# A change to a kernel

A Trainium2 kernel in Tile for eight cores. Each change is traced through the code before it is run; then its result is given, and at the end why.

## The inputs

From the reference program:

~~~python
kernel_name = 'mk_flamingo_gated_d1_seqx_r8_244991'
~~~

The reference program's inputs, by name, type and shape, before any split over the cores:

~~~text
x: bfloat16 [2, 512, 128]
ctx_768: bfloat16 [2, 154, 96]
g_xattn: bfloat16 [1]
g_ffn: bfloat16 [1]
L0_xattn_Wq: bfloat16 [128, 128]
L0_xattn_bq: bfloat16 [128]
L0_xattn_Wk: bfloat16 [96, 128]
L0_xattn_bk: bfloat16 [128]
L0_xattn_Wv: bfloat16 [96, 128]
L0_xattn_bv: bfloat16 [128]
L0_xattn_Wo: bfloat16 [128, 128]
L0_xattn_bo: bfloat16 [128]
L0_ffn_gate_w: bfloat16 [128, 8]
L0_ffn_w1: bfloat16 [8, 128, 512]
L0_ffn_b1: bfloat16 [8, 512]
L0_ffn_w2: bfloat16 [8, 512, 128]
L0_ffn_b2: bfloat16 [8, 128]
~~~

## The kernel

This version passes the check below.

~~~python
from concourse import mybir
BF = mybir.dt.bfloat16
F16 = mybir.dt.float16
F32 = mybir.dt.float32
AF = mybir.ActivationFunctionType
OP = mybir.AluOpType
AX = mybir.AxisListType
ET = mybir.EngineType
def input_shard_spec():
    return {
        "x": ("core_a", ("core_b", "hbm"), None),
        "ctx_768": ("core_a", None, None),
    }
def kernel(tc, ins, outs):
    nc = tc.nc
    out = outs[0]
    pe, dve, act, pool, sp = nc.tensor, nc.vector, nc.scalar, nc.gpsimd, nc.sync
    with tc.sbuf_pool(name="sb", bufs=1) as sb, tc.psum_pool(name="ps", bufs=1) as ps:
        def S(shape, dt, name):
            return sb.tile(shape, dt, name=name)
        def P(shape, dt, name, bank):
            return ps.tile(shape, dt, name=name, offset=bank * 2048)
        ident = S([128, 128], BF, "ident")
        onesb = S([128, 128], BF, "onesb")
        cmat = S([128, 128], BF, "cmat")
        x_s = S([128, 128], BF, "x_s")
        c_s = S([77, 192], BF, "c_s")
        wk = S([97, 128], BF, "wk")
        wv = S([97, 128], BF, "wv")
        wq = S([128, 128], BF, "wq")
        wo = S([128, 128], BF, "wo")
        bq = S([128, 128], BF, "bq")
        tie = S([128, 8], BF, "tie")
        bo = S([128, 1], BF, "bo")
        gw = S([128, 8], BF, "gw")
        g2 = S([128, 2], BF, "g2")
        w1 = S([128, 8, 512], BF, "w1")
        w2 = S([128, 8, 4, 128], BF, "w2")
        b1z = S([128, 512], BF, "b1z")
        b2z = S([128, 128], BF, "b2z")
        eps = S([128, 1], F32, "eps")
        cT = S([97, 256], BF, "cT")
        Vm = S([128, 4, 160], F16, "Vm")
        Vr = S([128, 4, 32], F16, "Vr")
        OM = S([128, 160], F16, "OM")
        OR = S([128, 32], F16, "OR")
        ohP = S([128, 4, 32], F16, "ohP")
        mask = S([128, 4], F32, "mask")
        mr = S([128, 4], F32, "mr")
        mrd = S([128, 32], F32, "mrd")
        mh = S([128, 16], F32, "mh")
        mhb = S([128, 32], BF, "mhb")
        sq2 = S([128, 2, 160], BF, "sq2")
        kc = S([128, 160], F16, "kc")
        n2 = S([32, 2], F32, "n2")
        bad = S([128, 1], BF, "bad")
        fl = S([1, 1], mybir.dt.int32, "fl")
        w1_d = ins["L0_ffn_w1"].rearrange("e d h -> d e h")
        w2_d = ins["L0_ffn_w2"].rearrange("e (p c) d -> p e (c d)", c=4)
        Km = [S([128, 128], F16, f"Km{j}") for j in range(4)]
        Pm = [S([128, 4, 128], BF, f"Pm{j}") for j in range(5)]
        sc = float(8 ** -0.5)
        M = S([128, 264], F16, "M")
        KR = S([128, 16, 32], F16, "KR")
        with tc.manual_schedule(engines={ET.PE, ET.Activation, ET.DVE, ET.Pool, ET.SP}):
            act.preload_act_table_set("natural_log_exp_and_others")
            dve.memset(onesb[:], 1.0)
            dve.memset(bq[:], 0.0)
            sp.dma_start(out=x_s[:], in_=ins["x"][0, :, :])
            sp.dma_start(out=wq[:], in_=ins["L0_xattn_Wq"][:, :])
            sp.dma_start(out=c_s[:], in_=ins["ctx_768"][0, :, :].rearrange("(p t) d -> p (t d)", t=2))
            sp.dma_start(out=wk[0:96, :], in_=ins["L0_xattn_Wk"][:, :])
            sp.dma_start(out=wk[96:97, :], in_=ins["L0_xattn_bk"][:].unsqueeze(0))
            sp.dma_start(out=g2[:, 0:1], in_=ins["g_xattn"][:].unsqueeze(0).to_broadcast([128, 1]))
            sp.dma_start(out=g2[:, 1:2], in_=ins["g_ffn"][:].unsqueeze(0).to_broadcast([128, 1]))
            sp.dma_start(out=wv[0:96, :], in_=ins["L0_xattn_Wv"][:, :])
            sp.dma_start(out=wo[:], in_=ins["L0_xattn_Wo"][:, :])
            pool.affine_select(ident[:], onesb[:], pattern=[[-1, 128]], compare_op=OP.is_equal, fill=0.0, base=0, channel_multiplier=1)
            pool.dma_start(out=bq[0:1, :], in_=ins["L0_xattn_bq"][:].unsqueeze(0))
            pool.dma_start(out=wv[96:97, :], in_=ins["L0_xattn_bv"][:].unsqueeze(0))
            pool.dma_start(out=gw[:], in_=ins["L0_ffn_gate_w"][:, :])
            pool.dma_start(out=bo[:], in_=ins["L0_xattn_bo"][:].unsqueeze(1))
            pool.memset(b1z[:], -1e30)
            for e in range(8):
                pool.memset(tie[:, e : e + 1], -e * 2.0**-31)
            for i in range(2):
                e = slice(4 * i, 4 * i + 4)
                sp.dma_start(out=w1[:, e, :], in_=w1_d[:, e, :])
                sp.dma_start(out=w2[:, e, :, :].rearrange("p e c d -> p e (c d)"), in_=w2_d[:, e, :])
            b1_d = ins["L0_ffn_b1"].rearrange("(i t) h -> t i h", t=2)
            for t in range(2):
                sp.dma_start(out=b1z[t : t + 103 : 34, :], in_=b1_d[t, :, :])
            dve.memset(eps[:], 1e-5)
            dve.memset(mhb[:], 0.0)
            dve.memset(sq2[:, 1, 128:160], 0.0)
            dve.memset(bad[:], 0.0)
            dve.memset(cT[:], 0.0)
            dve.memset(cT[96:97, 0:128], 1.0)
            dve.memset(cT[96:97, 128:256].rearrange("p (g k) -> p g k", g=4)[:, :, 0:26], 1.0)
            dve.memset(Vm[:], 0.0)
            dve.memset(OM[:], 0.0)
            dve.memset(OM[:].rearrange("p (j f) -> p j f", f=40)[:, :, 0:8], 1.0)
            dve.tensor_reduce(mask[:], ident[:].rearrange("p (q j d) -> p j q d", q=4, j=4), AX.XY, OP.add)
            dve.memset(OR[:], 0.0)
            for g in range(4):
                dve.memset(OR[32 * g : 32 * g + 26, 8 * g : 8 * g + 8], 1.0)
            dve.memset(b2z[:], 0.0)
            dve.memset(ohP[:], 0.0)
            act.activation(cmat[:], ident[:], AF.Copy, bias=-1.0 / 128)
            act.activation(M[:, 0:128], ident[:], AF.Copy, bias=-1.0 / 128)
            act.activation(M[:, 136:264], ident[:], AF.Copy)
            def dummy(k, t):
                for _ in range(k):
                    pe.matmul(t, lhsT=onesb[:], rhs=onesb[:])
            def dummy_halves(k, t):
                for i in range(2 * k):
                    c = slice(64 * (i % 2), 64 * (i % 2) + 64)
                    pe.matmul(t[:, c], lhsT=onesb[:], rhs=onesb[:, c])
            p_R = P([128, 4, 128], F32, "p_R", 4)
            p_d = p_R[:, 0, :]
            dummy_halves(16, p_d)
            p_xT = P([128, 128], BF, "p_xT", 0)
            pe.transpose(p_xT[:], x_s[:], ident[:])
            st1 = S([128, 6], F32, "st1")
            ag1 = S([128, 2], F32, "ag1")
            dve.bn_stats(st1[:], x_s[:])
            dve.bn_aggr(ag1[:], st1[:])
            dve.tensor_reduce(mh[:], ident[:].rearrange("p (h d) -> p h d", h=16), AX.X, OP.add)
            xT = S([128, 128], BF, "xT")
            act.activation(xT[:], p_xT[:], AF.Copy)
            p_cs = P([128, 128], F32, "p_cs", 3)
            dummy_halves(2, p_d)
            pe.matmul(p_cs[:], lhsT=onesb[:], rhs=wq[:])
            ln1 = S([128, 1], F32, "ln1")
            rs1 = S([128, 1], F32, "rs1")
            act.activation(ln1[:], ag1[:, 1:2], AF.Ln, bias=eps[:])
            csm = S([128, 128], F32, "csm")
            dve.tensor_tensor(csm[:], p_cs[:], ag1[:, 0:1].to_broadcast([128, 128]), OP.mult)
            dve.tensor_reduce(mr[:], ident[:].rearrange("p (r k) -> p r k", r=4), AX.X, OP.add)
            act.activation(rs1[:], ln1[:], AF.Exp, scale=-0.5)
            p_XW = P([128, 128], F32, "p_XW", 2)
            dummy_halves(1, p_d)
            pe.matmul(p_XW[:], lhsT=xT[:], rhs=wq[:])
            p_cT = P([96, 160], BF, "p_cT", 1)
            pe.transpose(p_cT[:, 0:77], c_s[:, 0:96], ident[0:77, 0:77])
            pe.transpose(p_cT[:, 80:157], c_s[:, 96:192], ident[0:77, 0:77])
            XW = S([128, 128], F16, "XW")
            dve.tensor_tensor(XW[:], p_XW[:], csm[:], OP.subtract)
            dg1 = S([128, 128], F16, "dg1")
            dve.tensor_scalar(dg1[:], ident[:], rs1[:], None, OP.mult)
            dve.tensor_copy(mrd[:].rearrange("p (r d) -> p r d", r=4), mr[:].unsqueeze(2).to_broadcast([128, 4, 8]))
            dve.tensor_copy(mhb[:, 0:16], mh[:])
            ga = S([128, 2], F32, "ga")
            gsn = S([128, 2], F32, "gsn")
            gt = S([128, 2], F32, "gt")
            ge = S([128, 2], F32, "ge")
            gd = S([128, 2], F32, "gd")
            gr = S([128, 2], F32, "gr")
            gn = S([128, 2], F32, "gn")
            cTv = p_cT[:].rearrange("p (t k) -> p t k", t=2)
            act.activation(cT[0:96, 0:128].rearrange("p (t k) -> p t k", t=2), cTv[:, :, 0:64], AF.Copy)
            act.activation(
                cT[0:96, 128:256].rearrange("p (g k) -> p g k", g=4)[:, :, 0:26].rearrange("p g (t k) -> p g t k", t=2),
                cTv[:, :, 64:77].unsqueeze(1).to_broadcast([96, 4, 2, 13]),
                AF.Copy,
            )
            p_Q = P([128, 128], F32, "p_Q", 5)
            p_K = P([128, 160], F32, "p_K", 7)
            p_V = P([128, 256], F32, "p_V", 6)
            dummy_halves(5, p_d)
            pe.matmul(p_K[:, 0:128], lhsT=wk[:], rhs=cT[:, 0:128], skip_group_check=True)
            pe.matmul(p_K[:, 128:160], lhsT=wk[:], rhs=cT[:, 128:160], skip_group_check=True)
            pe.matmul(p_Q[:], lhsT=bq[:], rhs=onesb[:], start=True, stop=False)
            pe.matmul(p_Q[:], lhsT=XW[:], rhs=dg1[:], start=False, stop=True)
            QT = S([128, 128], F16, "QT")
            act.activation(QT[:], p_Q[:], AF.Copy)
            def keys(j):
                dve.scalar_tensor_tensor(Km[j][:], p_K[:, 0:128], 1.0, mask[:, j : j + 1].to_broadcast([128, 128]), OP.mult, OP.mult)
            keys(0)
            keys(1)
            dve.scalar_tensor_tensor(ga[:], g2[:], -1.0, g2[:], OP.mult, OP.max)
            dve.tensor_scalar(gsn[:], g2[:], 0.0, 2.0, OP.is_ge, OP.mult)
            act.activation(ge[:], ga[:], AF.Exp, scale=-2.0)
            p_S = P([128, 4, 512], F32, "p_S", 0)
            def scores(j0):
                for j in (j0, j0 + 1):
                    for q in range(4):
                        s = slice(32 * q, 32 * q + 32)
                        pe.matmul(p_S[:, q, 128 * j : 128 * j + 128], lhsT=Km[j][s, 0:128], rhs=QT[s, :])
            p_Z = P([128, 128], F32, "p_Z", 6)
            def exp(j):
                if j < 4:
                    act.activation(Pm[j][:], p_S[:, :, 128 * j : 128 * j + 128], AF.Exp, scale=sc)
                else:
                    act.activation(Pm[4][:], p_R[:], AF.Exp, scale=sc)
            def values(j):
                if j < 4:
                    kw = dict(start=j == 0, stop=j == 3, skip_group_check=True)
                    for q in range(4):
                        s = slice(32 * q, 32 * q + 32)
                        pe.matmul(p_Z[s, :], lhsT=OM[:, 32 * j : 32 * j + 32], rhs=Pm[j][:, q, :], **kw)
                    for q in range(4):
                        s = slice(32 * q, 32 * q + 32)
                        pe.matmul(p_O[s, :], lhsT=Vm[:, q, 32 * j : 32 * j + 32], rhs=Pm[j][:, q, :], **kw)
                else:
                    kw = dict(start=False, stop=False, skip_group_check=True)
                    for c in range(4):
                        s = slice(32 * c, 32 * c + 32)
                        pe.matmul(p_Z[s, :], lhsT=OR[:], rhs=Pm[4][:, c, :], **kw)
                    for c in range(4):
                        s = slice(32 * c, 32 * c + 32)
                        pe.matmul(p_O[s, :], lhsT=Vr[:, c, :], rhs=Pm[4][:, c, :], **kw)
            woT = S([128, 128], BF, "woT")
            WoM = S([128, 264], F16, "WoM")
            bog = S([128, 128], F16, "bog")
            Mlo = S([128, 8], BF, "Mlo")
            WoMlo = S([128, 8], BF, "WoMlo")
            dummy(3, p_d)
            scores(0)
            pe.matmul(p_V[:, 0:128], lhsT=cT[:, 0:128], rhs=wv[:], skip_group_check=True)
            pe.matmul(p_V[:, 128:256], lhsT=cT[:, 128:256], rhs=wv[:], skip_group_check=True)
            dummy(5, p_Q[:])
            exp(0)
            dve.tensor_copy(kc[:], p_K[:])
            for j in (2, 3):
                pool.tensor_tensor(Km[j][:], kc[:, 0:128], mask[:, j : j + 1].to_broadcast([128, 128]), OP.mult)
            pool.tensor_tensor(sq2[:, 1, 0:128], QT[:], QT[:], OP.mult)
            dve.scalar_tensor_tensor(
                KR[:],
                p_K[:, 128:160].unsqueeze(1).to_broadcast([128, 16, 32]),
                1.0,
                mh[:].unsqueeze(2).to_broadcast([128, 16, 32]),
                OP.mult,
                OP.mult,
            )
            dve.tensor_copy(
                Vm[:].rearrange("p q (j f) -> p q j f", f=40)[:, :, :, 0:8],
                p_V[:, 0:128].rearrange("p (q j d) -> p q j d", q=4, j=4),
            )
            dve.scalar_tensor_tensor(
                Vr[:],
                p_V[:, 128:256].rearrange("p (c f) -> p c f", c=4),
                1.0,
                mrd[:].unsqueeze(1).to_broadcast([128, 4, 32]),
                OP.mult,
                OP.mult,
            )
            dve.tensor_tensor(sq2[:, 0, :], kc[:], kc[:], OP.mult)
            for c in range(4):
                pe.matmul(p_R[:, c, :], lhsT=KR[:, 4 * c : 4 * c + 4, :], rhs=QT[:])
            exp(1)
            p_oT = P([128, 136], F32, "p_oT", 7)
            pe.matmul(p_oT[:, 0:128], lhsT=wo[:], rhs=ident[:], skip_group_check=True)
            pe.matmul(p_oT[:, 128:136], lhsT=cmat[:], rhs=gw[:], skip_group_check=True)
            dummy(4, p_Q[:])
            scores(2)
            p_O = P([128, 128], F32, "p_O", 5)
            values(0)
            exp(4)
            exp(2)
            dve.tensor_copy(woT[:], p_oT[:, 0:128])
            dve.tensor_scalar(M[:, 128:136], p_oT[:, 128:136], 0.5, None, OP.mult)
            dve.tensor_scalar(gd[:], ge[:], 1.0, None, OP.add)
            dve.tensor_scalar(gn[:], ge[:], -1.0, 1.0, OP.mult, OP.add)
            dve.scalar_tensor_tensor(Mlo[:], p_oT[:, 128:136], 0.5, M[:, 128:136], OP.mult, OP.subtract)
            dve.reciprocal(gr[:], gd[:])
            dve.scalar_tensor_tensor(gn[:], gsn[:], -1.0, gn[:], OP.add, OP.mult)
            dve.tensor_tensor(gt[:], gn[:], gr[:], OP.mult)
            values(1)
            pool.tensor_tensor(bog[:], bo[:].to_broadcast([128, 128]), gt[:, 0:1].to_broadcast([128, 128]), OP.mult)
            pool.dma_start(out=b2z[0:8, :], in_=ins["L0_ffn_b2"][:, :])
            values(4)
            p_n2 = P([32, 320], F32, "p_n2", 4)
            pe.matmul(p_n2[:], lhsT=mhb[:], rhs=sq2[:].rearrange("p t k -> p (t k)"))
            dve.tensor_reduce(n2[:], p_n2[:].rearrange("p (t k) -> p t k", t=2), AX.X, OP.max)
            dve.tensor_scalar(bad[0:32, :], n2[:, 0:1], n2[:, 1:2], 32768.0, OP.mult, OP.is_ge)
            p_wm = P([128, 264], F32, "p_wm", 7)
            pe.matmul(p_wm[:], lhsT=woT[:], rhs=M[:], start=True, stop=False, skip_group_check=True)
            pe.matmul(p_wm[:, 128:136], lhsT=woT[:], rhs=Mlo[:], start=False, stop=True, skip_group_check=True)
            dve.tensor_scalar(WoM[:], p_wm[:], gt[:, 0:1], None, OP.mult)
            exp(3)
            values(2)
            values(3)
            p_f = P([128, 1], F32, "p_f", 1)
            pe.matmul(p_f[:], lhsT=onesb[:], rhs=bad[:])
            dve.tensor_copy(fl[:], p_f[0:1, :])
            dve.scalar_tensor_tensor(WoMlo[:], p_wm[:, 128:136], gt[:, 0:1], WoM[:, 128:136], OP.mult, OP.subtract)
            p_C = P([128, 128], F32, "p_C", 7)
            p_X = P([128, 136], F32, "p_X", 4)
            p_CT = P([128, 128], F32, "p_CT", 0)
            kw = dict(start=False, stop=False, skip_group_check=True)
            pe.matmul(p_CT[:], lhsT=M[:, 0:128], rhs=xT[:], start=True, stop=False)
            pe.matmul(p_CT[:], lhsT=M[:, 0:128], rhs=bog[:], start=False, stop=False)
            pe.matmul(p_X[:], lhsT=xT[:], rhs=M[:, 128:264], start=True, stop=False, skip_group_check=True)
            pe.matmul(p_X[:], lhsT=bog[:], rhs=M[:, 128:264], **kw)
            pe.matmul(p_X[:, 0:8], lhsT=xT[:], rhs=Mlo[:], **kw)
            pe.matmul(p_X[:, 0:8], lhsT=onesb[:], rhs=tie[:], **kw)
            pe.matmul(p_X[:, 0:8], lhsT=bog[:], rhs=Mlo[:], **kw)
            pe.matmul(p_C[:], lhsT=xT[:], rhs=M[:, 0:128], start=True, stop=False, skip_group_check=True)
            pe.matmul(p_C[:], lhsT=bog[:], rhs=M[:, 0:128], **kw)
            p_d = P([128, 128], F32, "p_dd", 3)[:]
            lnZ = S([128, 128], F32, "lnZ")
            rZ = S([128, 128], F32, "rZ")
            oT = S([128, 128], F16, "oT")
            act.activation(lnZ[:], p_Z[:], AF.Ln)
            act.activation(rZ[:], lnZ[:], AF.Exp, scale=-1.0)
            dve.tensor_tensor(oT[:], p_O[:], rZ[:], OP.mult)
            lim = 10000.0 / sc
            def guarded():
                ma = S([128, 4], F32, "ma")
                mb = S([128, 4], F32, "mb")
                sK = S([128, 512], F32, "sK")
                rK = S([128, 128], F32, "rK")
                mq = S([128, 4, 32], BF, "mq")
                Of = S([128, 128], F32, "Of")
                Zl = S([128, 128], F32, "Zl")
                Zr = S([128, 128], F32, "Zr")
                for q in range(4):
                    s = slice(32 * q, 32 * q + 32)
                    p_a = P([128, 512], F32, f"p_a{q}", 1)
                    p_b = P([128, 512], F32, f"p_b{q}", 2)
                    p_c = P([128, 384], F32, f"p_c{q}", 3)
                    for j in range(4):
                        c = slice(128 * j, 128 * j + 128)
                        pe.matmul(p_a[:, c], lhsT=Km[j][s, :], rhs=QT[s, :], skip_group_check=True)
                        pe.matmul(p_b[:, c], lhsT=QT[s, :], rhs=Km[j][s, :], skip_group_check=True)
                    kr = KR[:, 4 * q : 4 * q + 4, :]
                    pe.matmul(p_c[:, 0:128], lhsT=QT[:], rhs=kr, skip_group_check=True)
                    pe.matmul(p_c[:, 128:256], lhsT=kr, rhs=QT[:], skip_group_check=True)
                    dve.tensor_reduce(ma[:], p_b[:].rearrange("p (j k) -> p j k", j=4), AX.X, OP.max)
                    dve.tensor_reduce(mb[:], p_c[:, 0:128].rearrange("p (j k) -> p j k", j=4)[:, :, 0:26], AX.X, OP.max)
                    dve.tensor_scalar(sK[:], p_a[:], lim, -lim, OP.min, OP.max)
                    dve.tensor_scalar(rK[:], p_c[:, 128:256], lim, -lim, OP.min, OP.max)
                    dve.tensor_tensor(ma[:], ma[:], mb[:], OP.max)
                    dve.tensor_scalar(mq[:], ma[:].unsqueeze(2).to_broadcast([128, 4, 32]), lim, -lim, OP.min, OP.max)
                    for j in range(4):
                        pe.matmul(p_b[:, 128 * j : 128 * j + 128], lhsT=mq[:, j, 0:1].to_broadcast([128, 128]), rhs=ident[:], skip_group_check=True)
                    pe.matmul(p_c[:, 256:384], lhsT=mq[:].rearrange("p j k -> p (j k)"), rhs=ident[:], skip_group_check=True)
                    for a, m in ((sK[:], p_b[:]), (rK[:], p_c[:, 256:384])):
                        dve.tensor_tensor(a, a, m, OP.subtract)
                        dve.tensor_scalar(a, a, 100.0, None, OP.min)
                    for j in range(4):
                        act.activation(Pm[j][:, q, :], sK[:, 128 * j : 128 * j + 128], AF.Exp, scale=sc)
                    act.activation(Pm[4][:, q, :], rK[:], AF.Exp, scale=sc)
                for j in (0, 4, 1, 2, 3):
                    values(j)
                act.activation(Zl[:], p_Z[:], AF.Ln)
                act.activation(Zr[:], Zl[:], AF.Exp, scale=-1.0)
                act.activation(Of[:], p_O[:], AF.Copy)
                pool.tensor_tensor(oT[:], Of[:], Zr[:], OP.mult)
            flag = nc.values_load(fl[0:1, 0:1], engines=[ET.PE, ET.Activation, ET.DVE, ET.Pool], skip_runtime_bounds_check_because="only compared with zero")
            with tc.If(flag != 0, preferred_fallthrough_block=False):
                guarded()
            p_h = [P([128, 4, 128], F32, f"p_h{i}", i) for i in range(1, 4)]
            p_d = p_h[2][:, 0, :]
            pe.matmul(p_C[:], lhsT=oT[:], rhs=WoM[:, 0:128], start=False, stop=True, skip_group_check=True)
            pe.matmul(p_X[:], lhsT=oT[:], rhs=WoM[:, 128:264], **kw)
            pe.matmul(p_X[:, 0:8], lhsT=oT[:], rhs=WoMlo[:], start=False, stop=True, skip_group_check=True)
            pe.matmul(p_CT[:], lhsT=WoM[:, 0:128], rhs=oT[:], start=False, stop=True)
            dummy(9, p_d)
            sq = S([128, 128], F32, "sq")
            ssq = S([128, 1], F32, "ssq")
            ln2 = S([128, 1], F32, "ln2")
            rs2 = S([128, 1], F32, "rs2")
            rs2h = S([128, 1], F16, "rs2h")
            dmA = [S([128, 128], BF, f"dmA{t}") for t in range(2)]
            mx = S([128, 1], F32, "mx")
            mx2 = S([128, 2], F32, "mx2")
            mA = S([128, 2], F32, "mA")
            x1T = S([128, 128], F16, "x1T")
            ohT = S([128, 128], F16, "ohT")
            xnT = [S([128, 128], F16, f"xnT{t}") for t in range(2)]
            act.activation(sq[:], p_C[:], AF.Square, accum_out=ssq[:])
            dve.tensor_reduce(mx[:], p_X[:, 0:8], AX.X, OP.max)
            dve.tensor_reduce(mx2[:], p_X[:, 0:8].rearrange("p (i t) -> p t i", t=2), AX.X, OP.max)
            dve.tensor_tensor(mA[:], mx2[:], mx[:].to_broadcast([128, 2]), OP.is_equal)
            dve.tensor_tensor(
                ohP[:, :, 0:8],
                p_X[:, 0:8].unsqueeze(1).to_broadcast([128, 4, 8]),
                mx[:].unsqueeze(2).to_broadcast([128, 4, 8]),
                OP.is_equal,
            )
            for t in range(2):
                (dve, pool)[t].tensor_tensor(dmA[t][:], ident[:], mA[:, t : t + 1].to_broadcast([128, 128]), OP.mult)
            p_oh = P([128, 128], F32, "p_oh", 6)
            pe.matmul(p_oh[:], lhsT=ohP[:].rearrange("p g e -> p (g e)"), rhs=ident[:])
            dve.tensor_copy(ohT[:], p_oh[:])
            act.activation(ln2[:], ssq[:], AF.Ln, scale=1.0 / 128, bias=eps[:])
            act.activation(x1T[:], p_CT[:], AF.Copy)
            act.activation(rs2h[:], ln2[:], AF.Exp, scale=-0.5)
            p_h.insert(0, P([128, 4, 128], F32, "p_h0", 0))
            act.preload_act_table_set("gelu_and_others")
            p_n = [P([128, 128], F32, f"p_n{t}", (5, 7)[t]) for t in range(2)]
            for t in range(2):
                pe.matmul(p_n[t][:], lhsT=rs2h[:].to_broadcast([128, 128]), rhs=dmA[t][:])
            for t in range(2):
                dve.tensor_tensor(xnT[t][:], p_n[t][:], x1T[:], OP.mult)
            b1v = b1z[:].rearrange("p (m c) -> p m c", c=4)
            for c in range(4):
                for i in range(4):
                    s = slice(32 * i, 32 * i + 8)
                    pe.matmul(p_h[i][:, c, :], lhsT=b1v[s, :, c], rhs=ohT[s, :], start=c == 0, stop=False, skip_group_check=True)
            td = S([128, 8], F32, "td")
            tr = S([128, 8], F32, "tr")
            te = S([128, 8], F32, "te")
            ts = S([128, 1], F32, "ts")
            tw = S([128, 1], F32, "tw")
            sg = S([128, 1], F32, "sg")
            gAB = S([128, 2], F32, "gAB")
            x1r = S([128, 128], F32, "x1r")
            dve.tensor_copy(x1r[:], p_X[:, 8:136])
            hx = S([128, 1], F32, "hx")
            th = S([128, 8], F32, "th")
            dve.tensor_copy(rs2[:], rs2h[:])
            dve.scalar_tensor_tensor(hx[:], mx[:], -1.0, rs2[:], OP.mult, OP.mult)
            def router():
                act.activation(th[:], p_X[:, 0:8], AF.Tanh, scale=rs2[:], bias=hx[:])
                dve.tensor_scalar(td[:], th[:], -1.0, 1.0, OP.mult, OP.add)
                dve.reciprocal(tr[:], td[:])
                dve.scalar_tensor_tensor(te[:], th[:], 1.0, tr[:], OP.add, OP.mult)
                dve.tensor_reduce(ts[:], te[:], AX.X, OP.add)
                dve.reciprocal(tw[:], ts[:])
                dve.tensor_tensor(sg[:], tw[:], gt[:, 1:2], OP.mult)
                dve.tensor_scalar(gAB[:], mA[:], sg[:], None, OP.mult)
            p_B = P([128, 128], F32, "p_B", 7)
            base = S([128, 128], F32, "base")
            h = []
            for i in range(4):
                for t in range(2):
                    w1v = w1[:, 2 * i + t, :].rearrange("p (m c) -> p m c", c=4)
                    for c in range(4):
                        pe.matmul(p_h[i][:, c, :], lhsT=w1v[:, :, c], rhs=xnT[t][:], start=False, stop=t == 1 and c == 3, skip_group_check=True)
                hi = S([128, 4, 128], BF, f"h{i}")
                act.activation(hi[:], p_h[i][:], AF.Gelu)
                h.append(hi)
                if i == 0:
                    router()
            pe.matmul(p_B[:], lhsT=ohT[:], rhs=b2z[:])
            dve.scalar_tensor_tensor(base[:], p_B[:], sg[:], x1r[:], OP.mult, OP.add)
            p_Y = [P([128, 128], F32, f"p_Y{t}", (5, 6)[t]) for t in range(2)]
            for i, t in ((0, 0), (0, 1), (1, 0), (1, 1), (2, 0), (3, 0), (2, 1), (3, 1)):
                for c in range(4):
                    pe.matmul(p_Y[t][:], lhsT=h[i][:, c, :], rhs=w2[:, 2 * i + t, c, :], start=i == 0 and c == 0, stop=i == 3 and c == 3)
            accA = S([128, 128], F32, "accA")
            acc = S([128, 128], BF, "mine")
            dve.scalar_tensor_tensor(accA[:], p_Y[0][:], gAB[:, 0:1], base[:], OP.mult, OP.add)
            dve.scalar_tensor_tensor(acc[:], p_Y[1][:], gAB[:, 1:2], accA[:], OP.mult, OP.add)
        every = S([128, 1024], BF, "every")
        with tc.collective(replica_groups=[list(range(8))], shared_outs=[every[:]], sems=1) as cc:
            (recv,) = cc.sems
            cc.remote_dma_broadcast_einops(every[:], acc[:], remote_sem=recv, repeat="R (p f) d -> S (R p) (f d)", sizes={"f": 8})
            cc.wait_inc(recv, 16, acquire=[every[:]])
        nc.sync.dma_start(out=out[:, :, :].flatten().rearrange("(p f) -> p f", p=128), in_=every[:])
~~~

## The check

Each version is built for the chip and then run in the instruction-level simulator with its race detector on. The run must end, and the outputs must be finite and agree with the reference within bounds. A version can fail by a data race, a semaphore race, a deadlock, NaN or inf, wrong values, a read of memory that it has not written, or a refusal by the build. The simulator fills memory that was never written with NaN and refuses most reads of bytes that still belong to an earlier tile. Tile gives a tile its slot at its first write; tiles of one tag take their slots in the order in which the code first writes them, while other ready work may be reordered; a deadlock over slots is found when the kernel is built.

## Change 1, to the kernel above

~~~diff
--- before.py
+++ after.py
@@ -83,13 +83,13 @@
             pool.memset(b1z[:], -1e30)
             for e in range(8):
                 pool.memset(tie[:, e : e + 1], -e * 2.0**-31)
+            b1_d = ins["L0_ffn_b1"].rearrange("(i t) h -> t i h", t=2)
+            for t in range(2):
+                sp.dma_start(out=b1z[t : t + 103 : 34, :], in_=b1_d[t, :, :])
             for i in range(2):
                 e = slice(4 * i, 4 * i + 4)
                 sp.dma_start(out=w1[:, e, :], in_=w1_d[:, e, :])
                 sp.dma_start(out=w2[:, e, :, :].rearrange("p e c d -> p e (c d)"), in_=w2_d[:, e, :])
-            b1_d = ins["L0_ffn_b1"].rearrange("(i t) h -> t i h", t=2)
-            for t in range(2):
-                sp.dma_start(out=b1z[t : t + 103 : 34, :], in_=b1_d[t, :, :])
             dve.memset(eps[:], 1e-5)
             dve.memset(mhb[:], 0.0)
             dve.memset(sq2[:, 1, 128:160], 0.0)
@@ -179,7 +179,7 @@
             keys(0)
             keys(1)
             dve.scalar_tensor_tensor(ga[:], g2[:], -1.0, g2[:], OP.mult, OP.max)
-            dve.tensor_scalar(gsn[:], g2[:], 0.0, 2.0, OP.is_ge, OP.mult)
+            dve.tensor_scalar(gsn[:], g2[:], 0.0, -0.5, OP.is_ge, OP.add)
             act.activation(ge[:], ga[:], AF.Exp, scale=-2.0)
             p_S = P([128, 4, 512], F32, "p_S", 0)
             def scores(j0):
@@ -225,6 +225,10 @@
             for j in (2, 3):
                 pool.tensor_tensor(Km[j][:], kc[:, 0:128], mask[:, j : j + 1].to_broadcast([128, 128]), OP.mult)
             pool.tensor_tensor(sq2[:, 1, 0:128], QT[:], QT[:], OP.mult)
+            pool.tensor_scalar(gn[:], gr[:], 4.0, -2.0, OP.mult, OP.add)
+            pool.tensor_tensor(gt[:], gn[:], gsn[:], OP.mult)
+            pool.tensor_tensor(bog[:], bo[:].to_broadcast([128, 128]), gt[:, 0:1].to_broadcast([128, 128]), OP.mult)
+            pool.dma_start(out=b2z[0:8, :], in_=ins["L0_ffn_b2"][:, :])
             dve.scalar_tensor_tensor(
                 KR[:],
                 p_K[:, 128:160].unsqueeze(1).to_broadcast([128, 16, 32]),
@@ -245,60 +249,41 @@
                 OP.mult,
                 OP.mult,
             )
+            dve.tensor_scalar(gd[:], ge[:], 1.0, None, OP.add)
+            dve.reciprocal(gr[:], gd[:])
             dve.tensor_tensor(sq2[:, 0, :], kc[:], kc[:], OP.mult)
             for c in range(4):
                 pe.matmul(p_R[:, c, :], lhsT=KR[:, 4 * c : 4 * c + 4, :], rhs=QT[:])
             exp(1)
-            p_oT = P([128, 136], F32, "p_oT", 7)
+            p_oT = P([128, 456], F32, "p_oT", 7)
             pe.matmul(p_oT[:, 0:128], lhsT=wo[:], rhs=ident[:], skip_group_check=True)
             pe.matmul(p_oT[:, 128:136], lhsT=cmat[:], rhs=gw[:], skip_group_check=True)
             dummy(4, p_Q[:])
             scores(2)
+            pe.matmul(p_oT[0:32, 136:456], lhsT=mhb[:], rhs=sq2[:].rearrange("p t k -> p (t k)"), skip_group_check=True)
             p_O = P([128, 128], F32, "p_O", 5)
             values(0)
             exp(4)
             exp(2)
+            dve.tensor_reduce(n2[:], p_oT[0:32, 136:456].rearrange("p (t k) -> p t k", t=2), AX.X, OP.max)
             dve.tensor_copy(woT[:], p_oT[:, 0:128])
+            dve.tensor_scalar(bad[0:32, :], n2[:, 0:1], n2[:, 1:2], 32768.0, OP.mult, OP.is_ge)
             dve.tensor_scalar(M[:, 128:136], p_oT[:, 128:136], 0.5, None, OP.mult)
-            dve.tensor_scalar(gd[:], ge[:], 1.0, None, OP.add)
-            dve.tensor_scalar(gn[:], ge[:], -1.0, 1.0, OP.mult, OP.add)
             dve.scalar_tensor_tensor(Mlo[:], p_oT[:, 128:136], 0.5, M[:, 128:136], OP.mult, OP.subtract)
-            dve.reciprocal(gr[:], gd[:])
-            dve.scalar_tensor_tensor(gn[:], gsn[:], -1.0, gn[:], OP.add, OP.mult)
-            dve.tensor_tensor(gt[:], gn[:], gr[:], OP.mult)
             values(1)
-            pool.tensor_tensor(bog[:], bo[:].to_broadcast([128, 128]), gt[:, 0:1].to_broadcast([128, 128]), OP.mult)
-            pool.dma_start(out=b2z[0:8, :], in_=ins["L0_ffn_b2"][:, :])
             values(4)
-            p_n2 = P([32, 320], F32, "p_n2", 4)
-            pe.matmul(p_n2[:], lhsT=mhb[:], rhs=sq2[:].rearrange("p t k -> p (t k)"))
-            dve.tensor_reduce(n2[:], p_n2[:].rearrange("p (t k) -> p t k", t=2), AX.X, OP.max)
-            dve.tensor_scalar(bad[0:32, :], n2[:, 0:1], n2[:, 1:2], 32768.0, OP.mult, OP.is_ge)
+            exp(3)
+            values(2)
+            p_f = P([128, 1], F32, "p_f", 4)
+            pe.matmul(p_f[:], lhsT=onesb[:], rhs=bad[:])
             p_wm = P([128, 264], F32, "p_wm", 7)
             pe.matmul(p_wm[:], lhsT=woT[:], rhs=M[:], start=True, stop=False, skip_group_check=True)
             pe.matmul(p_wm[:, 128:136], lhsT=woT[:], rhs=Mlo[:], start=False, stop=True, skip_group_check=True)
+            dve.tensor_copy(fl[:], p_f[0:1, :])
             dve.tensor_scalar(WoM[:], p_wm[:], gt[:, 0:1], None, OP.mult)
-            exp(3)
-            values(2)
             values(3)
-            p_f = P([128, 1], F32, "p_f", 1)
-            pe.matmul(p_f[:], lhsT=onesb[:], rhs=bad[:])
-            dve.tensor_copy(fl[:], p_f[0:1, :])
+            p_d = P([128, 128], F32, "p_dd", 3)[:]
             dve.scalar_tensor_tensor(WoMlo[:], p_wm[:, 128:136], gt[:, 0:1], WoM[:, 128:136], OP.mult, OP.subtract)
-            p_C = P([128, 128], F32, "p_C", 7)
-            p_X = P([128, 136], F32, "p_X", 4)
-            p_CT = P([128, 128], F32, "p_CT", 0)
-            kw = dict(start=False, stop=False, skip_group_check=True)
-            pe.matmul(p_CT[:], lhsT=M[:, 0:128], rhs=xT[:], start=True, stop=False)
-            pe.matmul(p_CT[:], lhsT=M[:, 0:128], rhs=bog[:], start=False, stop=False)
-            pe.matmul(p_X[:], lhsT=xT[:], rhs=M[:, 128:264], start=True, stop=False, skip_group_check=True)
-            pe.matmul(p_X[:], lhsT=bog[:], rhs=M[:, 128:264], **kw)
-            pe.matmul(p_X[:, 0:8], lhsT=xT[:], rhs=Mlo[:], **kw)
-            pe.matmul(p_X[:, 0:8], lhsT=onesb[:], rhs=tie[:], **kw)
-            pe.matmul(p_X[:, 0:8], lhsT=bog[:], rhs=Mlo[:], **kw)
-            pe.matmul(p_C[:], lhsT=xT[:], rhs=M[:, 0:128], start=True, stop=False, skip_group_check=True)
-            pe.matmul(p_C[:], lhsT=bog[:], rhs=M[:, 0:128], **kw)
-            p_d = P([128, 128], F32, "p_dd", 3)[:]
             lnZ = S([128, 128], F32, "lnZ")
             rZ = S([128, 128], F32, "rZ")
             oT = S([128, 128], F16, "oT")
@@ -349,6 +334,19 @@
                 act.activation(Of[:], p_O[:], AF.Copy)
                 pool.tensor_tensor(oT[:], Of[:], Zr[:], OP.mult)
             flag = nc.values_load(fl[0:1, 0:1], engines=[ET.PE, ET.Activation, ET.DVE, ET.Pool], skip_runtime_bounds_check_because="only compared with zero")
+            p_C = P([128, 128], F32, "p_C", 7)
+            p_X = P([128, 136], F32, "p_X", 4)
+            p_CT = P([128, 128], F32, "p_CT", 0)
+            kw = dict(start=False, stop=False, skip_group_check=True)
+            pe.matmul(p_CT[:], lhsT=M[:, 0:128], rhs=xT[:], start=True, stop=False)
+            pe.matmul(p_CT[:], lhsT=M[:, 0:128], rhs=bog[:], start=False, stop=False)
+            pe.matmul(p_X[:], lhsT=xT[:], rhs=M[:, 128:264], start=True, stop=False, skip_group_check=True)
+            pe.matmul(p_X[:], lhsT=bog[:], rhs=M[:, 128:264], **kw)
+            pe.matmul(p_X[:, 0:8], lhsT=xT[:], rhs=Mlo[:], **kw)
+            pe.matmul(p_X[:, 0:8], lhsT=onesb[:], rhs=tie[:], **kw)
+            pe.matmul(p_X[:, 0:8], lhsT=bog[:], rhs=Mlo[:], **kw)
+            pe.matmul(p_C[:], lhsT=xT[:], rhs=M[:, 0:128], start=True, stop=False, skip_group_check=True)
+            pe.matmul(p_C[:], lhsT=bog[:], rhs=M[:, 0:128], **kw)
             with tc.If(flag != 0, preferred_fallthrough_block=False):
                 guarded()
             p_h = [P([128, 4, 128], F32, f"p_h{i}", i) for i in range(1, 4)]
~~~

### Trace

**1. Hunks in order.**
- The `b1z` DMAs (SBUF, SP queue) move ahead of the `w1`/`w2` DMAs.
- `gsn` changes from `is_ge, mult 2.0` to `is_ge, add -0.5`.
- Four Pool instructions are placed after the `sq2[:, 1, 0:128]` product. They write `gn` from `gr`, `gt` from `gn` and `gsn`, `bog`, and `b2z[0:8, :]`.
- `gd` and `gr` move up on DVE, to just after the `Vr` write.
- `p_oT` grows from 136 to 456 columns in bank 7. The norm matmul now writes `p_oT[0:32, 136:456]`, and `p_n2` in bank 4 is gone.
- `n2` and `bad` move up. The old `gd`, `gn`, `gr`, `gt`, `bog` and `b2z` lines are removed.
- `exp(3)` and `values(2)` move before `p_wm`. `p_f` goes from bank 1 to bank 4, and the `fl` copy moves.
- `p_C`, `p_X`, `p_CT` and their opening matmuls move behind `values_load`.

**2. `b1z` DMAs.** `pool.memset(b1z[:], -1e30)` is still printed above the two DMAs, so the write-after-write dependency has the same direction. For t=0 the rows are 0, 34, 68, 102; for t=1 they are 1, 35, 69, 103. The slices are unchanged and the `w1`/`w2` destinations are disjoint from `b1z`. Only queue position differs, so this closes.

**3. Gate algebra.** Does the new formula equal the old one? Old: `gt = (gsn-1)*(1-ge)/(1+ge)` with `gsn` 2 or 0, giving sign times (1-e)/(1+e). New: `gsn` is 1-0.5 = 0.5 or 0-0.5 = -0.5, and `gn = 4*gr - 2`. With `gr = 1/(1+e)`, gn*0.5 = 2/(1+e) - 1 = (1-e)/(1+e). The sign matches too. For a gate of 0, e = 1, gr = 0.5, gn = 0 and gt = 0. The arithmetic is equivalent, provided `gr` holds the reciprocal when it is read.

**4. Who writes `gr` before its first read?** In printed order after the change:
- `pool.tensor_tensor(sq2[:, 1, 0:128], QT[:], QT[:], OP.mult)`
- `pool.tensor_scalar(gn[:], gr[:], 4.0, -2.0, OP.mult, OP.add)`
- `pool.tensor_tensor(gt[:], gn[:], gsn[:], OP.mult)`
- the `bog` product and the `b2z` DMA
- the DVE writes of `KR`, `Vm` and `Vr`
- `dve.tensor_scalar(gd[:], ge[:], 1.0, None, OP.add)`
- `dve.reciprocal(gr[:], gd[:])`

The `gn` line reads `gr`. A search upward for a writer finds only `gr = S([128, 2], F32, "gr")`, which is an allocation and not a write. No memset or DMA names `gr`. The only writer in the whole kernel is the `reciprocal`, and it comes later in the code.

**5. Could the other engine run first and save it?** Pool and DVE are separate queues, so the reciprocal might in time precede the Pool read. Dependencies, however, are recorded as each instruction is traced, through the tile's access history. When the `gn` line is traced, the history of `gr` is empty, so there is no read-after-write edge to wait on. When `reciprocal` is traced afterwards, the history holds the Pool read. The recorded edge is write-after-read: DVE must wait for Pool. The order is thus fixed the wrong way round on every schedule, rather than left open. `gr` is also not in a loop, so no earlier trip could have supplied a value, and its pool has `bufs=1` with a name of its own. A slot is given to a tile at its first write, and this read precedes that. The bytes are therefore unwritten, or not yet the tile's at all. The failure does not depend on timing.

**6. Is it a race instead?** A race needs two accesses that nothing orders. Here the later write is ordered after the read, so the fault is the read itself. If the read were allowed to run, the NaN fill would pass through `gn`, `gt`, `bog` and `WoM` into `p_C` and `p_X`. That would be a consequence of the same read and is met after it.

**7. Operand legality of the Pool instructions.** `gn`, `gr`, `gt`, `gsn`, `bo` and `bog` are all SBUF tiles, so the bar on GPSIMD touching PSUM, which the Trainium skill's PSUM page states, is not met. The `b2z` DMA follows `dve.memset(b2z[:], 0.0)` in the code. Nothing here adds a second fault.

**8. `p_oT` in bank 7.** 456 × 4 = 1824 bytes, under 2048. The three matmuls each start their own group: columns 0:128, 128:136, and 136:456 on partitions 0 to 31. Does the third start damage the first two? The Trainium skill's PSUM page says a starting matmul clears the written bits of the bank and quadrants and leaves the data. No later matmul accumulates into those columns before `p_wm` opens with `start=True`, so the values survive. Both halves of `sq2` and its zeroed tail 128:160 are written above the matmul, and `mhb` as well. This closes.

**9. `n2`, `bad`, `p_f`.** `n2` reads `p_oT[0:32, 136:456]` after its matmul, `bad[0:32, :]` follows `n2`, and the rest of `bad` is zeroed by memset. `p_f` takes bank 4 from `p_R`, whose last reader `exp(4)` is printed earlier, as is every dummy matmul into the old `p_d` in that bank. `fl` is copied before `p_X` takes bank 4.

**10. `exp(3)`, `values` and the moved group.** `scores(2)` writes columns for j=2 and j=3 before `exp(3)`. `values` keeps its order 0, 1, 4, 2, 3, so the first start and last stop hold. `p_C` takes bank 7 after the `WoMlo` read of `p_wm`, and `p_CT` takes bank 0 after `exp(3)`, the last `p_S` read. `guarded()` uses banks 1 to 3 and `p_Z` and `p_O`, so banks 0, 4 and 7 stay untouched. The new `p_dd` receives no matmul before `p_d` is rebound to `p_h[2]`.

**11. Weighing.** All other hunks hold as far as the printed lines go. The fault in steps 4 and 5 is certain on every schedule: `gr` is read by Pool before its only write, and the recorded dependency holds the write behind the read. The forecast is a read of never-written memory, with NaN in the gate as the less likely way for it to be reported first.

Verdict before the run: it reads memory that it has not written, or goes out of bounds (chance of passing: 3 in 100).

### Result

The version read memory that it had not written, or went out of bounds.

~~~text
concourse.bass_interp.WorkerFailure: Worker process crashed during simulation: 1 (exit code 1), 2 (exit code 1), 3 (exit code 1), 4 (exit code 1), 5 (exit code 1), 6 (exit code 1), 7 (exit code 1), 8 (exit code 1)
Worker 1 raised RuntimeError: Attempt to read data for sbuf tensor gr_274 (id: 65) accessed memory that's uninitialized
(The other workers' errors are in this exception's `raised`, and on stderr.)
~~~

## Trying a fix

Steps 4 and 5 found this fault. The message's `gr_274` is `gr`, read by Pool's `gn` line above its only writer, `dve.reciprocal`. The `gn`, `gt` and `bog` lines must follow that writer in the code; moving the four Pool lines there keeps both queues' own orders.

~~~diff
--- before.py
+++ after.py
@@ -226,8 +226,4 @@
                 pool.tensor_tensor(Km[j][:], kc[:, 0:128], mask[:, j : j + 1].to_broadcast([128, 128]), OP.mult)
             pool.tensor_tensor(sq2[:, 1, 0:128], QT[:], QT[:], OP.mult)
-            pool.tensor_scalar(gn[:], gr[:], 4.0, -2.0, OP.mult, OP.add)
-            pool.tensor_tensor(gt[:], gn[:], gsn[:], OP.mult)
-            pool.tensor_tensor(bog[:], bo[:].to_broadcast([128, 128]), gt[:, 0:1].to_broadcast([128, 128]), OP.mult)
-            pool.dma_start(out=b2z[0:8, :], in_=ins["L0_ffn_b2"][:, :])
             dve.scalar_tensor_tensor(
                 KR[:],
@@ -252,4 +248,8 @@
             dve.tensor_scalar(gd[:], ge[:], 1.0, None, OP.add)
             dve.reciprocal(gr[:], gd[:])
+            pool.tensor_scalar(gn[:], gr[:], 4.0, -2.0, OP.mult, OP.add)
+            pool.tensor_tensor(gt[:], gn[:], gsn[:], OP.mult)
+            pool.tensor_tensor(bog[:], bo[:].to_broadcast([128, 128]), gt[:, 0:1].to_broadcast([128, 128]), OP.mult)
+            pool.dma_start(out=b2z[0:8, :], in_=ins["L0_ffn_b2"][:, :])
             dve.tensor_tensor(sq2[:, 0, :], kc[:], kc[:], OP.mult)
             for c in range(4):
~~~

Pool's `gn` line now depends on the reciprocal, and `gt` and `bog` follow from it before their readers. `gd` needs only `ge`, and no DVE line up to the reciprocal needs the four moved results, so no waiting cycle arises. No tile or bank changes. What remains is a fault that the first one hid, in the shared bank of `p_oT` or in the group moved behind `values_load`; steps 8 to 10 find none. Chance of passing: 92 in 100.

The patched version passed the check.

The run confirms that the read of `gr` was the one fault the check met; it tests no hunk alone, and the patched version was not run on a chip. The patch cures the fault and adds no order beyond the data's own. It keeps every part of the change. The `gd` and `gr` lines could instead move up, above Pool's `gn` line, which would take Pool's wait off the `KR`, `Vm` and `Vr` writes.

## Why change 1 failed

Tile records dependencies in the order in which the code is traced, so a read can wait only for a writer traced before it, which for the `gn` line means one printed above it. The rule comes from the language's dependency tracking. Before the change `gn` was computed from `ge`, and `gr` was read only by the `gt` line, printed after the reciprocal.

A chip would be harmed too (not run): with no wait on the reciprocal, `gt` would be formed from whatever SBUF held, and `gt` scales `bog`, `WoM` and `sg`.

The trace in hindsight. The forecast before the first run was right. Step 4 decided it by its upward search, and step 5 by the direction of the recorded edge; the message settles step 6's choice between a race and the read itself. Recounting gives the same numbers: 456 × 4 = 1824 bytes in bank 7, `b1z` rows 0, 34, 68, 102 and 1, 35, 69, 103, and the gate algebra 2/(1+e) - 1 = (1-e)/(1+e). No second fault was named, and none showed: the patched version keeps the moved bank 4, bank 7 and `b1z` lines that steps 2 and 8 to 10 closed, and it passed.

To carry over. When a change moves a read, moves a writer or alters what an instruction reads, search back in traced order from each such read for a writer of those bytes; a writer traced only later, on whichever engine's queue, gives the read nothing to wait for.
